# A change to a kernel

A Trainium2 kernel in raw Bass for eight cores. Each change is traced through the code before it is run; then its result is given, and at the end why.

## The inputs

From the reference program:

~~~python
kernel_name = 'mk_recurrent_d1_jaxref_1024_1e9bef'
~~~

The reference program's inputs, by name, type and shape, before any split over the cores:

~~~text
L0_attn_x: float32 [16, 2048, 1024]
L0_attn_Wq: float32 [1024, 1024]
L0_attn_Wk: float32 [1024, 1024]
L0_attn_Wv: float32 [1024, 2048]
L0_attn_Wg: float32 [1024, 2048]
L0_attn_Wo: float32 [2048, 1024]
L0_attn_gn_weight: float32 [512]
L0_ffn_w_gate: int32 [3072, 1024]
L0_ffn_w_up: int32 [3072, 1024]
L0_ffn_w_down: int32 [1024, 3072]
~~~

## The kernel

This version passes the check below. Parts that the changes do not touch are left out, as marked.

~~~python
import numpy as np
import ml_dtypes
import concourse.bass as bass
import concourse.mybir as mybir
from concourse.bass_utils import run_bass_kernel_spmd
BF = ml_dtypes.bfloat16
F32 = mybir.dt.float32
BF16 = mybir.dt.bfloat16
I32 = mybir.dt.int32
AF = mybir.ActivationFunctionType
ALU = mybir.AluOpType
NCORE = 8
SEQ = 2
T = 2048
D = 1024
H = 4
DV = 512
KC = D // 128
HID = 3072
HM = HID // 128
NB = 4
NCH = 16
EPS = 1e-5
Q127 = 1.0 / 127.0
SQRT2 = 1.4142135623730951
MAGIC = float(0x5F3759DF)
GAMMAS = [1.0 - 2.0 ** (-5.0 - h) for h in range(H)]
GC = [g ** 128 for g in GAMMAS]
class Sem:
    def __init__(self, nc, name):
        self.h = nc.alloc_semaphore(name)
        self.n = 0
class Lane:
    def __init__(self):
        self.q = []
        self.seen = {}
    def wait(self, *toks):
        for tok in toks:
            if tok is None:
                continue
            sem, v = tok
            if v <= 0 or self.seen.get(sem, 0) >= v:
                continue
            self.seen[sem] = v
            self.q.append((None, sem, v))
    def do(self, fn, sem=None, k=1):
        self.q.append((fn, sem, k))
        if sem is None:
            return None
        sem.n += k
        return (sem, sem.n)
    def replay(self, eng):
        for fn, sem, k in self.q:
            if fn is None:
                eng.wait_ge(sem.h, k)
            else:
                ins = fn(eng)
                if sem is not None:
                    ins.then_inc(sem.h, k)
def _host_consts():
    f = np.arange(128, dtype=np.float64)
    inv_freq = 1.0 / (10000.0 ** (2.0 * f / 256.0))
    ang = np.outer(inv_freq, np.arange(T, dtype=np.float64))
    cosb = np.cos(ang).astype(BF)
    sinb = np.sin(ang).astype(BF)
    j = np.arange(128)
    idm = np.zeros((128, 256), dtype=np.float64)
    idm[:, 0:128] = np.eye(128)
    idm[:, 128:256] = (j[None, :] >= j[:, None])
    sml = np.zeros((128, 8), dtype=np.float64)
    for h in range(H):
        sml[:, h] = GAMMAS[h] ** (127.0 - j)
        c = GAMMAS[h] ** (j + 1.0) / 16.0
        sml[:, 4 + h] = 1024.0 * EPS / (c * c)
    return cosb, sinb, idm.astype(BF), sml.astype(np.float32)
def build_nc():
    nc = bass.Bass("TRN2", target_bir_lowering=False)
    DT = nc.dram_tensor
    x_d = DT("x", [SEQ * T, D], F32, kind="ExternalInput")
    wq_d = DT("wq", [H, 128, 2048], F32, kind="ExternalInput")
    wk_d = DT("wk", [H, 128, 2048], F32, kind="ExternalInput")
    wv_d = DT("wv", [H, 128, 4096], F32, kind="ExternalInput")
    wg_d = DT("wgt", [H, 128, 4096], F32, kind="ExternalInput")
    wo_d = DT("wo", [128, 16 * D], F32, kind="ExternalInput")
    gn_d = DT("gn", [128, 4], F32, kind="ExternalInput")
    fgw_d = DT("fgw", [HM, 128, D], I32, kind="ExternalInput")
    fuw_d = DT("fuw", [HM, 128, D], I32, kind="ExternalInput")
    fdw_d = DT("fdw", [128, HM * D], I32, kind="ExternalInput")
    cos_d = DT("cosb", [128, T], BF16, kind="ExternalInput")
    sin_d = DT("sinb", [128, T], BF16, kind="ExternalInput")
    idm_d = DT("idm", [128, 256], BF16, kind="ExternalInput")
    sml_d = DT("sml", [128, 8], F32, kind="ExternalInput")
    wgu_bf = DT("wgu_bf", [HM, 128, 2048], BF16, kind="Internal")
    og_sp = DT("og_sp", [SEQ * NCH, 128, 2048], BF16, kind="Internal")
    out_d = DT("out", [SEQ * T, D], F32, kind="ExternalOutput")
    base = (nc.sbuf_base + 31) // 32 * 32
    room = (nc.sbuf_usable_end - base) // 32 * 32
    nc.alloc_sbuf_tensor("arena", [128, room // 2], BF16)
    pos = [base]
    def at(name, cols, dt, offset):
        return nc.alloc_sbuf_tensor_at(name, [128, cols], dt, offset=offset)
    def take(nbytes):
        o = pos[0]
        pos[0] += (nbytes + 31) // 32 * 32
        assert pos[0] <= base + room, (pos[0], base + room)
        return o
    def new(name, cols, dt):
        return at(name, cols, dt, take(cols * (4 if dt == F32 else 2)))
    cos_sb = new("cos_sb", T, BF16)
    sin_sb = new("sin_sb", T, BF16)
    idm_sb = new("idm_sb", 256, BF16)
    sml_sb = new("sml_sb", 8, F32)
    gn_sb = new("gn_sb", 4, F32)
    ss_sb = new("ss_sb", 4, F32)
    st_sb = new("st_sb", 2 * 12, F32)
    mv_sb = new("mv_sb", 2 * 2, F32)
    nl_sb = new("nl_sb", 2 * 4, F32)
    nr_sb = new("nr_sb", 4 * 4, F32)
    xnT = new("xnT", KC * T, BF16)
    o_wo = take(32768)
    wo_sb = at("wo_sb", 16 * D, BF16, o_wo)
    xa = at("xa", 8 * D, F32, o_wo)
    r1 = take(24576)
    wgu = at("wgu", 6 * 2048, BF16, r1)
    r2 = take(49152)
    wd_sb = at("wd_sb", HM * D, BF16, r2)
    WB = []
# ... lines 128 to 133 left out
    BL = []
# ... lines 135 to 139 left out
    ogl = at("ogl", 2 * 2048, BF16, z1)
# ... lines 141 to 148 left out
    ox = [at("ox0", D, F32, z3), at("ox1", D, F32, z2), at("ox2", D, F32, z2 + 4096)]
    z4 = take(4096)
    g2 = at("g2", D, F32, z4)
    atm = at("atm", 2 * 128, BF16, z4)
    dump = at("dump", 512, BF16, z4 + 512)
    st0 = at("st0", 4 * 12, F32, z4 + 1536)
    mv0 = at("mv0", 4 * 2, F32, z4 + 1536 + 256)
    nl0 = at("nl0", 20, F32, z4 + 1536 + 320)
    sg = new("sg", 3 * 512, BF16)
    xl = new("xl", 2 * D, F32)
    xn = new("xn", 2 * D, BF16)
    ring = [nc.alloc_psum_tensor(f"R{i}", [128, 512], F32) for i in range(4)]
    OA = nc.alloc_psum_tensor("OA", [128, 1024], F32)
    U = nc.alloc_psum_tensor("U", [128, 1024], F32)
    S = {n: Sem(nc, n) for n in (
        "pe act dve poolc const gn wo0 "
        "xl0 xl1 xa0 xa1 xa2 xa3 xa4 xa5 xa6 xa7 ox0 ox1 ox2 st0 st1 st2 "
        "ogs0 ogs1 ogs2 ogs3 kt0 kt1 xt0 xt1 xt2 xt3 ogl0 ogl1 cs0 cs1 cs2 cs3 "
        "wgu0 wgu1 wgu2 wgu3 wgu4 wgu5 wdb wdc pc0 pc1 pc2 pc3 "
        "wqA wkA wvA wgA wqB wkB wvB wgB wqC wkC wvC wgC").split()}
    PE, ACT, DVE, POOL, SP = Lane(), Lane(), Lane(), Lane(), Lane()
    sPE, sACT, sDVE, sPC = S["pe"], S["act"], S["dve"], S["poolc"]
    def dma(lane, sem, out, in_):
        return lane.do(lambda e: e.dma_start(out=out, in_=in_), sem, 16)
    def dma_t(sem, out, in_):
        return SP.do(lambda e: e.dma_start_transpose(out=out, in_=in_), sem, 16)
    ring_free = [None] * 4
    ring_i = [0]
    free = {"U": None, ("O", 0): None, ("O", 1): None}
    g2_free = [None]
    w_tok = {}
    w_use = [None] * 3
    xn_tok = {}
    xl_tok, xl_free = [None] * 2, [None] * 2
    xn_free = [None] * 2
    blk_free = [dict(q=None, k=None, v=None, g=None) for _ in range(2)]
    rope_tok, v_tok, g_tok = {}, {}, {}
    rope_last = [None]
    ox_tok, ox_free = [None] * 3, [None] * 3
    kt_tok, kt_free = {}, [None] * 2
    eraw_free = [None] * 2
    t_const = [None]
    gn_tok = [None]
    def consts():
        for o_, i_ in ((idm_sb, idm_d), (sml_sb, sml_d)):
            t_const[0] = dma(SP, S["const"], o_[:, :], i_[:, :])
    def gn_load():
        gn_tok[0] = dma(SP, S["gn"], gn_sb[:, :], gn_d[:, :])
    cs_tok = [None] * NB
    def cs_load(n):
        for o_, i_ in ((cos_sb, cos_d), (sin_sb, sin_d)):
            cs_tok[n] = dma(SP, S[f"cs{n}"], o_[:, n * 512:(n + 1) * 512], i_[:, n * 512:(n + 1) * 512])
    def rsqrt16(lane, sem, tok, v, y, a, z):
        lane.wait(tok)
        t = lane.do(lambda e: e.tensor_scalar(out=y.bitcast(I32), in0=v.bitcast(I32), scalar1=-0.5,
                                              scalar2=MAGIC, op0=ALU.mult, op1=ALU.add), sem)
        for p, q, c in ((y, z, -3.0), (z, y, -12.0)):
            lane.wait(t)
            t = lane.do(lambda e, p=p: e.tensor_scalar(out=a, in0=p, scalar1=p, scalar2=v,
                                                       op0=ALU.mult, op1=ALU.mult), sem)
            lane.wait(t)
            t = lane.do(lambda e, p=p, q=q, c=c: e.tensor_scalar(out=q, in0=a, scalar1=c, scalar2=p,
                                                                 op0=ALU.add, op1=ALU.mult), sem)
        return t
    def ln_load(s, t):
        b = t % 2
        SP.wait(xl_free[b])
        row = s * T + t * 128
        xl_tok[b] = dma(SP, S[f"xl{b}"], xl[:, b * D:(b + 1) * D], x_d[row:row + 128, :])
    def ln_norm(s, t):
# ... lines 219 to 232 left out
        t3 = DVE.do(lambda e: e.tensor_scalar(out=xn[:, b * D:(b + 1) * D], in0=xs,
                                              scalar1=mv_sb[:, b * 2:b * 2 + 1],
                                              scalar2=nl_sb[:, b * 4 + 1:b * 4 + 2],
                                              op0=ALU.subtract, op1=ALU.mult), sDVE)
        xl_free[b] = t3
        return t3
    xa_tok, xa_free = [None] * 8, [None] * 8
    xn0_free = [None] * 8
    def xa_load(t):
        q = t % 8
        SP.wait(xa_free[q])
        xa_tok[q] = dma(SP, S[f"xa{q}"], xa[:, q * D:(q + 1) * D], x_d[t * 128:(t + 1) * 128, :])
    st_last = [None] * 4
    def ln0_stats(t):
        c = t % 4
        xs = xa[:, (t % 8) * D:(t % 8 + 1) * D]
        DVE.wait(xa_tok[t % 8], st_last[c])
        DVE.do(lambda e: e.bn_stats(out=st0[:, c * 12:c * 12 + 6], in_=xs[:, 0:512]))
        t0 = DVE.do(lambda e: e.bn_stats(out=st0[:, c * 12 + 6:c * 12 + 12], in_=xs[:, 512:1024]), sDVE)
        DVE.wait(t0)
        st_last[c] = DVE.do(lambda e: e.bn_aggr(out=mv0[:, c * 2:c * 2 + 2],
                                                in_=st0[:, c * 12:c * 12 + 12]), sDVE)
    def ln0_chain(c0, m):
        v, y, z, a, nb = (nl0[:, o + c0:o + c0 + m] for o in (0, 4, 8, 12, 16))
        mv = mv0[:, 2 * c0:2 * (c0 + m)].rearrange("p (t w) -> p w t", w=2)
        DVE.wait(st_last[c0 + m - 1])
        t = DVE.do(lambda e: e.tensor_scalar(out=v, in0=mv[:, 1, :], scalar1=256.0, scalar2=256.0 * EPS,
                                             op0=ALU.mult, op1=ALU.add), sDVE)
        DVE.wait(t)
        t = DVE.do(lambda e: e.tensor_scalar(out=y.bitcast(I32), in0=v.bitcast(I32), scalar1=-0.5,
                                             scalar2=MAGIC, op0=ALU.mult, op1=ALU.add), sDVE)
        for p, q, k in ((y, z, -3.0), (z, y, -12.0)):
            DVE.wait(t)
            t = DVE.do(lambda e, p=p: e.tensor_mul(out=a, in0=p, in1=p), sDVE)
            DVE.wait(t)
            t = DVE.do(lambda e: e.tensor_mul(out=a, in0=a, in1=v), sDVE)
            DVE.wait(t)
            t = DVE.do(lambda e, p=p, q=q, k=k: e.scalar_tensor_tensor(out=q, in0=a, scalar=k, in1=p,
                                                                       op0=ALU.add, op1=ALU.mult), sDVE)
        DVE.wait(t)
        return DVE.do(lambda e: e.scalar_tensor_tensor(out=nb, in0=mv[:, 0, :], scalar=-1.0, in1=y,
                                                       op0=ALU.mult, op1=ALU.mult), sDVE)
    def ln0_apply(t, t_chain, act):
        c, b = t % 4, t % 8
        xs = xa[:, b * D:(b + 1) * D]
        dst = xn0[:, b * D:(b + 1) * D]
        if not act:
            DVE.wait(t_chain, xn0_free[b])
            tok = DVE.do(lambda e: e.tensor_scalar(out=dst, in0=xs, scalar1=mv0[:, c * 2:c * 2 + 1],
                                                   scalar2=nl0[:, 4 + c:5 + c],
                                                   op0=ALU.subtract, op1=ALU.mult), sDVE)
        else:
            ACT.wait(t_chain, xn0_free[b])
            tok = ACT.do(lambda e: e.activation(out=dst, in_=xs, func=AF.Identity, scale=nl0[:, 4 + c:5 + c],
                                                bias=nl0[:, 16 + c:17 + c]), sACT)
        xa_free[b] = tok
        st_last[c] = tok
        return tok
    def xnT_tile(t):
        return xnT[:, :].rearrange("p (k t) -> p k t", k=KC)[:, :, t * 128:(t + 1) * 128]
    def ln_trans_pe(t, t_norm):
        r = ring_i[0] % 4
        ring_i[0] += 1
        X = ring[r][:, :].bitcast(BF16)
        PE.wait(t_const[0], t_norm, ring_free[r])
        def tr(e):
            for k in range(KC):
                ins = e.transpose(X[:, k * 128:(k + 1) * 128],
                                  xn0[:, t * D + k * 128:t * D + (k + 1) * 128], idm_sb[:, 0:128])
            return ins
        t_pe = PE.do(tr, sPE)
        xn0_free[t % 8] = t_pe
        ACT.wait(t_pe)
        ring_free[r] = ACT.do(lambda e: e.copy(out=xnT_tile(t), in_=X.rearrange("p (k t) -> p k t", k=KC)), sACT)
        xn_tok[(0, t)] = ring_free[r]
    def ln0_trans(t, t_norm):
        b = t % 8
        SP.wait(t_norm)
        xn_tok[(0, t)] = xn0_free[b] = dma_t(S[f"xt{t % 4}"], xnT_tile(t), xn0[:, b * D:(b + 1) * D])
    def ln_trans(s, t, t_norm, t_room):
        b = t % 2
        SP.wait(t_norm, t_room)
        xn_tok[(s, t)] = xn_free[b] = dma_t(S[f"xt{t % 4}"], xnT_tile(t), xn[:, b * D:(b + 1) * D])
    def group(mm, *toks):
        r = ring_i[0] % 4
        ring_i[0] += 1
        PE.wait(ring_free[r], *toks)
        def go(e):
            for k in range(KC):
                l, m = mm(k)
                ins = e.matmul(ring[r][:, :], l, m, start=(k == 0), stop=(k == KC - 1))
            return ins
        return r, PE.do(go, sPE)
    def g_qk(s, bi, which, d):
        h, n = bi // 4, bi % 4
        wi = (0, 1, 2, 1)[h]
        w = WB[wi][which]
        r, tok = group(lambda k: (w[:, k * 256 + d * 128:k * 256 + (d + 1) * 128],
                                  xnT[:, k * T + n * 512:k * T + (n + 1) * 512]),
                       w_tok[(s, h, which)], *(xn_tok[(s, 4 * n + u)] for u in range(4)))
        e0 = which * 1024 + d * 512
        ACT.wait(tok, eraw_free[which])
        t_ev = ACT.do(lambda e: e.copy(out=eraw[:, e0:e0 + 512], in_=ring[r][:, :]), sACT)
        ring_free[r] = t_ev
        if d == 1:
            rope(s, bi, which, t_ev)
    def rope(s, bi, which, t_ev):
        n, sl = bi % 4, bi % 2
        er = eraw[:, which * 1024:(which + 1) * 1024].rearrange("p (d t) -> p d t", d=2)
        c_ = cos_sb[:, n * 512:(n + 1) * 512].unsqueeze(1).to_broadcast([128, 2, 512])
        s_ = sin_sb[:, n * 512:(n + 1) * 512].unsqueeze(1).to_broadcast([128, 2, 512])
        A3 = ropeA[:, :].rearrange("p (d t) -> p d t", d=2)
        B3 = ropeB[:, :].rearrange("p (d t) -> p d t", d=2)
        dst = BL[sl][which]
        DVE.wait(cs_tok[n], t_ev, rope_last[0])
        DVE.do(lambda e: e.tensor_mul(out=A3, in0=er, in1=c_))
        t1 = DVE.do(lambda e: e.tensor_mul(out=B3, in0=er, in1=s_), sDVE)
        eraw_free[which] = t1
        DVE.wait(t1, blk_free[sl]["q" if which == 0 else "k"])
        DVE.do(lambda e: e.tensor_sub(out=dst[:, 0:512], in0=ropeA[:, 0:512], in1=ropeB[:, 512:1024]))
        rope_tok[(s, bi, which)] = DVE.do(
            lambda e: e.tensor_add(out=dst[:, 512:1024], in0=ropeA[:, 512:1024], in1=ropeB[:, 0:512]), sDVE)
        rope_last[0] = rope_tok[(s, bi, which)]
        if which == 1:
            SP.wait(rope_last[0], kt_free[sl], ox_free[0])
            kt_tok[(s, bi)] = dma_t(S[f"kt{sl}"], ktok[:, sl * 1024:(sl + 1) * 1024].rearrange("p (c t) -> p c t", c=8),
                                    dst[:, :])
    def g_vg(s, bi, which, cc):
        h, n, sl = bi // 4, bi % 4, bi % 2
        wi = (0, 1, 2, 1)[h]
        w = WB[wi][which]
        t0 = n * 512 + cc * 128
        r, tok = group(lambda k: (xnT[:, k * T + t0:k * T + t0 + 128], w[:, k * 512:(k + 1) * 512]),
                       w_tok[(s, h, which)], xn_tok[(s, 4 * n + cc)])
        dst = BL[sl][which][:, cc * 512:(cc + 1) * 512]
        if which == 2:
            ACT.wait(t_const[0], tok, blk_free[sl]["v"])
            t_ev = ACT.do(lambda e: e.activation(out=dst, in_=ring[r][:, :], func=AF.Identity,
                                                 scale=sml_sb[:, h:h + 1]), sACT)
            v_tok[(s, bi, cc)] = t_ev
        else:
            ACT.wait(tok, blk_free[sl]["g"])
            t_ev = ACT.do(lambda e: e.activation(out=dst, in_=ring[r][:, :], func=AF.Silu), sACT)
            g_tok[(s, bi, cc)] = t_ev
        ring_free[r] = t_ev
        if which == 3 and cc == 3:
            w_use[wi] = tok
    def proj(s, bi, g):
        if g < 4:
            g_qk(s, bi, g // 2, g % 2)
        else:
            g_vg(s, bi, 2 if g < 8 else 3, g % 4)
    class Ret:
        def __init__(self, s):
            self.s = s
            self.m, self.u, self.o, self.st, self.sq, self.og, self.r = ({} for _ in range(7))
            self.store = [None] * 4
            self.og_room = ox_free[2]
        def where(self, i):
            h, c = i // 16, i % 16
            bi = h * 4 + c // 4
            return h, c, bi, c % 4, bi % 2
        def scores(self, i):
# ... lines 396 to 398 left out
            ring_i[0] += 1
            PE.wait(rope_tok[(self.s, bi, 0)], rope_tok[(self.s, bi, 1)], ring_free[r])
            def sc(e):
                for d in range(2):
                    o = d * 512 + cc * 128
                    ins = e.matmul(ring[r][:, 0:128], kT[:, o:o + 128], qT[:, o:o + 128],
                                   start=(d == 0), stop=(d == 1))
                return ins
            t_at = PE.do(sc, sPE)
            DVE.wait(t_const[0], t_at, self.o.get(i - 2), g2_free[0])
            a = (i % 2) * 128
            self.m[i] = DVE.do(lambda e: e.scalar_tensor_tensor(
# ... lines 411 to 413 left out
        def upd(self, i):
# ... lines 415 to 418 left out
            b = sl * 1024 + cc * 128
            PE.wait(kt_tok[(self.s, bi)], v_tok[(self.s, bi, cc)], free["U"])
            def um(e):
                for d in range(2):
                    ins = e.matmul(U[:, d * 512:(d + 1) * 512], ktok[:, b + d * 512:b + d * 512 + 128],
                                   vt[:, cc * 512:(cc + 1) * 512], start=True, stop=True)
                return ins
            self.u[i] = PE.do(um, sPE)
            if cc == 3 or c == 14:
                kt_free[sl] = self.u[i]
            DVE.wait(self.u[i], self.o.get(i - 1))
            dst, src = Sb[(c + 1) % 2], Sb[c % 2]
            if c == 0:
                self.st[i + 1] = DVE.do(lambda e: e.tensor_copy(out=dst[:, :], in_=U[:, :]), sDVE)
            else:
                DVE.wait(self.st[i])
                self.st[i + 1] = DVE.do(lambda e: e.scalar_tensor_tensor(
                    out=dst[:, :], in0=src[:, :], scalar=float(GC[h]), in1=U[:, :],
                    op0=ALU.mult, op1=ALU.add), sDVE)
            free["U"] = self.st[i + 1]
        def out(self, i):
# ... lines 440 to 442 left out
            ob = (i % 2) * 512
            PE.wait(self.m[i], v_tok[(self.s, bi, cc)], free["O", i % 2])
            if c > 0:
                PE.wait(self.st[i])
            def om(e):
                ins = e.matmul(OA[:, ob:ob + 512], atm[:, a:a + 128], vt[:, cc * 512:(cc + 1) * 512],
                               start=True, stop=(c == 0))
                if c > 0:
                    for d in range(2):
                        o = d * 512 + cc * 128
                        ins = e.matmul(OA[:, ob:ob + 512], qT[:, o:o + 128],
                                       Sb[c % 2][:, d * 512:(d + 1) * 512], start=False, stop=(d == 1))
                return ins
            self.o[i] = PE.do(om, sPE)
            ACT.wait(self.o[i], self.og.get(i - 4), self.sq.get(i - 1), g2_free[0])
            self.sq[i] = ACT.do(lambda e: e.activation(
                out=dump[:, :], in_=OA[:, ob:ob + 512], func=AF.Square, scale=SQRT2,
                accum_out=ss_sb[:, i % 4:i % 4 + 1]), sACT)
            q = i % 4
            POOL.wait(t_const[0], self.sq[i], self.og.get(i - 4))
            v_ = nr_sb[:, 4 * q:4 * q + 1]
            t = POOL.do(lambda e: e.tensor_scalar(
# ... lines 465 to 473 left out
        def gate(self, i):
            h, c, bi, cc, sl = self.where(i)
            gg = BL[sl][3]
            q = i % 4
            DVE.wait(self.r[i], g_tok[(self.s, bi, cc)], self.store[i % 4], self.og_room)
            b, ob = (i % 4) * 512, (i % 2) * 512
            self.og[i] = DVE.do(lambda e: e.scalar_tensor_tensor(
# ... lines 481 to 483 left out
            if cc == 3:
                blk_free[sl]["g"] = self.og[i]
            SP.wait(self.og[i])
            self.store[i % 4] = dma(SP, S[f"ogs{i % 4}"], og_sp[self.s * NCH + c, :, h * 512:(h + 1) * 512],
                                    og[:, b:b + 512])
        def slot(self, j):
            i, part = j // 3, j % 3
            if part == 0:
                if 0 <= i < 64:
                    self.upd(i)
            elif part == 1:
                if 0 <= i + 1 < 64:
                    self.scores(i + 1)
                if 0 <= i - 1 < 64:
                    self.gate(i - 1)
            else:
                if 0 <= i < 64:
                    self.out(i)
    w_src = ((wq_d, "wq"), (wk_d, "wk"), (wv_d, "wv"), (wg_d, "wg"))
    def w_load(s, h, which, j):
        wi = (0, 1, 2, 1)[h]
        src, p = w_src[which]
        POOL.wait(w_use[wi])
        if (s, h) == (0, 2):
            POOL.wait(*xn0_free)
        w_tok[(s, h, which)] = dma(POOL, S[p + "ABC"[wi]], WB[wi][which][:, j * 1024:(j + 1) * 1024],
                                   src[h, :, j * 1024:(j + 1) * 1024])
    def w_pieces(s, h):
        return [(s, h, w, j) for w in ((2, 0, 1, 3) if (s, h) == (0, 0) else (0, 1, 2, 3)) for j in range(4 if w > 1 else 2)]
    pc_tok = [None] * 4
    def precast(m, up):
        q = m // 6
        pc_tok[q] = dma(POOL, S[f"pc{q}"], wgu_bf[m, :, up * 1024:(up + 1) * 1024], (fgw_d, fuw_d)[up][m, :, :])
    wo_tok = [None]
    def wo_load(k):
        POOL.wait(*xa_free)
        wo_tok[0] = dma(POOL, S["wo0"], wo_sb[:, k * D:(k + 1) * D], wo_d[:, k * D:(k + 1) * D])
    def wo_scale():
        POOL.wait(wo_tok[0], gn_tok[0])
        for k in range(16):
            wo_tok[0] = POOL.do(lambda e, k=k: e.tensor_scalar(
                out=wo_sb[:, k * D:(k + 1) * D], in0=wo_sb[:, k * D:(k + 1) * D],
                scalar1=gn_sb[:, k % 4:k % 4 + 1], scalar2=2.0, op0=ALU.mult, op1=ALU.mult), sPC)
    def wd_load(m):
        up = m // 12
        POOL.wait(w_use[1 + up])
        wd_tok[up] = dma(POOL, S["wdc" if up else "wdb"], wd_sb[:, m * D:(m + 1) * D], fdw_d[:, m * D:(m + 1) * D])
    paced = {}
    def pace(s, first, last, fns):
        for n, f in enumerate(fns):
            paced.setdefault((s, first + n * (last - first + 1) // len(fns)), []).append(f)
    for s_ in range(SEQ):
        for h_, first, last in ((1, 2, 11), (2, 18, 27), (3, 30, 37)):
            pace(s_, first, last, [lambda a=a: w_load(*a) for a in w_pieces(s_, h_)])
        pace(s_, 46, 61, [lambda m=m: wd_load(m) for m in range(12, 24)])
    pieces = [lambda m=m, up=up: precast(m, up) for m in range(HM) for up in range(2)]
# ... lines 540 to 552 left out
    def wgu_load(m):
        q = n_wgu[0] % 6
        n_wgu[0] += 1
        SP.wait(wgu_free[q], pc_tok[m // 6])
        wgu_tok[q] = dma(SP, S[f"wgu{q}"], wgu[:, q * 2048:(q + 1) * 2048], wgu_bf[m, :, :])
    def gate_up(s, b, m, up):
        q = m % 6
        w0 = q * 2048 + up * 1024
        r, tok = group(lambda k: (wgu[:, w0 + k * 128:w0 + (k + 1) * 128],
                                  xnT[:, k * T + b * 512:k * T + (b + 1) * 512]),
                       wgu_tok[q])
        g0 = (m % 3) * 512
        if not up:
            ACT.wait(tok, sg_free[m % 3])
            t_ev = ACT.do(lambda e: e.activation(out=sg[:, g0:g0 + 512], in_=ring[r][:, :],
                                                 func=AF.Silu, scale=Q127), sACT)
            ring_free[r] = t_ev
            h_tok["g", m] = t_ev
        else:
            wgu_free[q] = tok
            DVE.wait(tok, h_tok["g", m], f_last[0])
            if b == 0:
                DVE.wait(*(blk_free[m // 12][w] for w in "qkvg"))
# ... lines 576 to 581 left out
    ogl_tok, ogl_free = [None] * 2, [None] * 2
    def ogl_load(s, t, ret):
        q = t % 2
        SP.wait(ogl_free[q], *ret.store)
        ogl_tok[q] = dma_t(S[f"ogl{q}"], ogl[:, q * 2048:(q + 1) * 2048].rearrange("p (c t) -> p c t", c=16),
                           og_sp[s * NCH + t, :, :])
    def ox_load(s, t):
        q = t % 3
        row = s * T + t * 128
        SP.wait(ox_free[q])
        ox_tok[q] = dma(SP, S[f"ox{q}"], ox[q][:, :], x_d[row:row + 128, :])
    def tile_out(s, b, tt):
        t = b * 4 + tt
        PE.wait(free["U"], wd_tok[0], wd_tok[1])
        n_last = [None]
        def fm(e, k):
            for n in range(2):
                ins = e.matmul(U[:, n * 512:(n + 1) * 512],
                               hT[:, k * 512 + tt * 128:k * 512 + (tt + 1) * 128],
                               wd_sb[:, k * D + n * 512:k * D + (n + 1) * 512],
                               start=(k == 0), stop=(k == HM - 1))
            return ins
        for k in range(HM):
            PE.wait(h_tok[k])
            n_last[0] = PE.do(lambda e, k=k: fm(e, k), sPE if k == HM - 1 else None)
        t_f = n_last[0]
        f_last[0] = t_f
        ACT.wait(t_f, g2_free[0])
        t_g = ACT.do(lambda e: e.activation(out=g2[:, :], in_=U[:, :], func=AF.Silu,
                                            scale=Q127 * Q127), sACT)
        free["U"] = t_g
        PE.wait(ogl_tok[t % 2], wo_tok[0], free["O", 0], free["O", 1])
        def sm(e):
            for k in range(16):
                for n in range(2):
                    ins = e.matmul(OA[:, n * 512:(n + 1) * 512],
                                   ogl[:, (t % 2) * 2048 + k * 128:(t % 2) * 2048 + (k + 1) * 128],
                                   wo_sb[:, k * D + n * 512:k * D + (n + 1) * 512],
                                   start=(k == 0), stop=(k == 15))
            return ins
        t_s = PE.do(sm, sPE)
        ogl_free[t % 2] = t_s
        DVE.wait(t_s, t_g)
        t_m = DVE.do(lambda e: e.tensor_mul(out=g2[:, :], in0=g2[:, :], in1=OA[:, :]), sDVE)
        free["O", 0] = free["O", 1] = t_m
        DVE.wait(t_m, ox_tok[t % 3])
        t_a = DVE.do(lambda e: e.tensor_add(out=ox[t % 3][:, :], in0=ox[t % 3][:, :], in1=g2[:, :]), sDVE)
        g2_free[0] = t_a
        SP.wait(t_a)
        row = s * T + t * 128
        ox_free[t % 3] = dma(SP, S[f"st{t % 3}"], out_d[row:row + 128, :], ox[t % 3][:, :])
        return t_f, t_s
    def warm(n):
        PE.wait(t_const[0])
        for _ in range(n):
            PE.do(lambda e: e.matmul(ring[3][:, 0:256], idm_sb[:, 0:128], idm_sb[:, :], start=True, stop=True))
    def order(s):
        qk, v, g = (0, 1, 2, 3), (4, 5, 6, 7), (8, 9, 10, 11)
        if s:
            return [(bi, x) for bi in range(16) for x in qk + v + g]
        first = [(0, v), (0, qk), (1, v), (0, g), (1, qk), (1, g)]
        for bi in (2, 3):
            first += [(bi, v[:2]), (bi, qk), (bi, v[2:]), (bi, g)]
        first += [(bi, qk + v + g) for bi in range(4, 16)]
        return [(bi, x) for bi, xs in first for x in xs]
    ln_tok = {}
    def ln0_pair(t):
        ln0_stats(t)
        ln0_stats(t + 1)
        ln_tok["c"] = ln0_chain(t % 4, 2)
    def apply0(t, act):
        ln_tok[t] = ln0_apply(t, ln_tok["c"], act)
    for t in (0, 1):
        xa_load(t)
    consts()
    for t in (2, 3, 4, 5):
        xa_load(t)
    cs_load(0)
    for t in (6, 7):
        xa_load(t)
    cs_load(1)
    for n, a_ in enumerate(w_pieces(0, 0)):
        if n in (2, 4, 8):
            POOL.wait(xa_tok[{2: 0, 4: 3, 8: 5}[n]])
        w_load(*a_)
    ACT.wait(t_const[0])
    ACT.do(lambda e: e.activation(out=dump[:, 0:128], in_=idm_sb[:, 0:128], func=AF.Silu))
    warm(32)
    ln0_pair(0)
    apply0(0, False)
    apply0(1, True)
    ln_trans_pe(0, ln_tok[0])
    ln_trans_pe(1, ln_tok[1])
    warm(24)
    ln0_pair(2)
    apply0(2, False)
    apply0(3, True)
    ln0_pair(4)
    for t in range(8, 12):
        xa_load(t)
    cs_load(2)
    cs_load(3)
    gn_load()
    def ln0_step(p):
        if p < 2:
            ln_trans_pe(p + 2, ln_tok[p + 2])
        elif p == 3:
            apply0(4, True)
            apply0(5, True)
        elif p == 5:
            ln0_pair(6)
            apply0(6, False)
        elif p == 7:
            apply0(7, True)
            ln_trans_pe(4, ln_tok[4])
            ln_trans_pe(5, ln_tok[5])
        elif p == 9:
            ln_trans_pe(6, ln_tok[6])
            ln_trans_pe(7, ln_tok[7])
            for t in range(12, 16):
                xa_load(t)
        elif 12 <= p < 40:
            t, n = 8 + 4 * (p // 12 - 1), p % 12
            if p < 24 and n < 4 or p >= 24 and n in (0, 1, 4, 6):
                ln0_stats(t + (n if p < 24 else (0, 1, 4, 6).index(n)))
            elif n == (4 if p < 24 else 7):
                ln_tok["c"] = ln0_chain(0, 4)
            elif n in (8, 10):
                for u in (t + n - 8, t + n - 7):
                    apply0(u, True)
                    ln0_trans(u, ln_tok[u])
    for s in range(SEQ):
        ret = Ret(s)
        for p, (bi, g) in enumerate(order(s)):
            ret.slot(p - 12)
            proj(s, bi, g)
            if s == 0:
                ln0_step(p)
            bi = p // 12
            if p % 12 < 11:
                continue
# ... lines 723 to 728 left out
        for b in range(NB):
            for m in range(HM):
# ... lines 731 to 736 left out
                if b == 0 and 1 <= m < 13:
                    POOL.wait(h_tok["g", m])
                    wd_load(m - 1)
                if s == 0 and b == 0 and m == 13:
                    wo_scale()
                if m == 18:
                    if b == 0:
                        ogl_free[0] = ogl_free[1] = ret.o[63]
                        SP.wait(rope_tok[(s, 15, 0)], rope_tok[(s, 15, 1)], *ret.store)
                    ogl_load(s, 4 * b, ret)
                    ogl_load(s, 4 * b + 1, ret)
# ... lines 748 to 770 left out
        if s + 1 < SEQ:
# ... lines 772 to 774 left out
            w_use[1] = w_use[2] = f_last[0]
            DVE.wait(ox_free[1])
    SP.wait(*ox_free)
    with nc.Block() as blk:
        @blk.sync
        def _(e):
            SP.replay(e)
        @blk.tensor
        def _(e):
            PE.replay(e)
        @blk.scalar
        def _(e):
            ACT.replay(e)
        @blk.vector
        def _(e):
            DVE.replay(e)
        @blk.gpsimd
        def _(e):
            POOL.replay(e)
    return nc
_NC_CACHE = None
def kernel(L0_attn_x, L0_attn_Wq, L0_attn_Wk, L0_attn_Wv, L0_attn_Wg,
# ... lines 797 to 801 left out
    C = np.ascontiguousarray
    x = f32(L0_attn_x)
    def heads(w, n):
        return C(f32(w).reshape(KC, 128, H, n).transpose(2, 1, 0, 3).reshape(H, 128, KC * n))
    wq, wk = heads(L0_attn_Wq, 256), heads(L0_attn_Wk, 256)
    wv, wg = heads(L0_attn_Wv, 512), heads(L0_attn_Wg, 512)
    wo = C(f32(L0_attn_Wo).reshape(16, 128, D).transpose(1, 0, 2).reshape(128, 16 * D))
    gn = C(f32(L0_attn_gn_weight).reshape(4, 128).T)
    def ffn(w):
        return C(i32(w).reshape(HM, 128, KC, 128).transpose(0, 3, 2, 1).reshape(HM, 128, D))
    fgw, fuw = ffn(L0_ffn_w_gate), ffn(L0_ffn_w_up)
    fdw = C(i32(L0_ffn_w_down).T.reshape(HM, 128, D).transpose(1, 0, 2).reshape(128, HM * D))
    cosb, sinb, idm, sml = _host_consts()
    if _NC_CACHE is None:
        _NC_CACHE = build_nc()
    nc = _NC_CACHE
    in_maps = []
    for c in range(NCORE):
        in_maps.append({
            "x": C(x[c * SEQ:(c + 1) * SEQ].reshape(SEQ * T, D)),
            "wq": wq, "wk": wk, "wv": wv, "wgt": wg, "wo": wo, "gn": gn,
            "fgw": fgw, "fuw": fuw, "fdw": fdw,
            "cosb": cosb, "sinb": sinb, "idm": idm, "sml": sml,
        })
    res = run_bass_kernel_spmd(nc, in_maps, core_ids=list(range(NCORE)))
    outs = [r["out"].reshape(SEQ, T, D) for r in res.results]
    return np.concatenate(outs, axis=0)
~~~

## The check

Each version is built for the chip and then run in the instruction-level simulator with its race detector on. The run must end, and the outputs must be finite and agree with the reference within bounds. A version can fail by a data race, a semaphore race, a deadlock, NaN or inf, wrong values, a read of memory that it has not written, or a refusal by the build. The simulator fills memory that was never written with NaN and refuses most reads of bytes that still belong to an earlier tile.

## Change 1, to the kernel above

~~~diff
--- before.py
+++ after.py
@@ -88,8 +88,7 @@
     fdw_d = DT("fdw", [128, HM * D], I32, kind="ExternalInput")
     cos_d = DT("cosb", [128, T], BF16, kind="ExternalInput")
     sin_d = DT("sinb", [128, T], BF16, kind="ExternalInput")
-    idm_d = DT("idm", [128, 256], BF16, kind="ExternalInput")
-    sml_d = DT("sml", [128, 8], F32, kind="ExternalInput")
+    cst_d = DT("cst", [128, 272], BF16, kind="ExternalInput")
     wgu_bf = DT("wgu_bf", [HM, 128, 2048], BF16, kind="Internal")
     og_sp = DT("og_sp", [SEQ * NCH, 128, 2048], BF16, kind="Internal")
     out_d = DT("out", [SEQ * T, D], F32, kind="ExternalOutput")
@@ -108,8 +107,10 @@
         return at(name, cols, dt, take(cols * (4 if dt == F32 else 2)))
     cos_sb = new("cos_sb", T, BF16)
     sin_sb = new("sin_sb", T, BF16)
-    idm_sb = new("idm_sb", 256, BF16)
-    sml_sb = new("sml_sb", 8, F32)
+    o_cst = take(544)
+    cst_sb = at("cst_sb", 272, BF16, o_cst)
+    idm_sb = at("idm_sb", 256, BF16, o_cst)
+    sml_sb = at("sml_sb", 8, F32, o_cst + 512)
     gn_sb = new("gn_sb", 4, F32)
     ss_sb = new("ss_sb", 4, F32)
     st_sb = new("st_sb", 2 * 12, F32)
@@ -161,7 +162,7 @@
     OA = nc.alloc_psum_tensor("OA", [128, 1024], F32)
     U = nc.alloc_psum_tensor("U", [128, 1024], F32)
     S = {n: Sem(nc, n) for n in (
-        "pe act dve poolc const gn wo0 "
+        "pe act dve poolc const gn wo0 w0 w1 w2 w3 w4 w5 w6 w7 w8 w9 w10 w11 "
         "xl0 xl1 xa0 xa1 xa2 xa3 xa4 xa5 xa6 xa7 ox0 ox1 ox2 st0 st1 st2 "
         "ogs0 ogs1 ogs2 ogs3 kt0 kt1 xt0 xt1 xt2 xt3 ogl0 ogl1 cs0 cs1 cs2 cs3 "
         "wgu0 wgu1 wgu2 wgu3 wgu4 wgu5 wdb wdc pc0 pc1 pc2 pc3 "
@@ -190,14 +191,14 @@
     t_const = [None]
     gn_tok = [None]
     def consts():
-        for o_, i_ in ((idm_sb, idm_d), (sml_sb, sml_d)):
-            t_const[0] = dma(SP, S["const"], o_[:, :], i_[:, :])
+        t_const[0] = dma(SP, S["const"], cst_sb[:, :], cst_d[:, :])
     def gn_load():
         gn_tok[0] = dma(SP, S["gn"], gn_sb[:, :], gn_d[:, :])
     cs_tok = [None] * NB
     def cs_load(n):
         for o_, i_ in ((cos_sb, cos_d), (sin_sb, sin_d)):
             cs_tok[n] = dma(SP, S[f"cs{n}"], o_[:, n * 512:(n + 1) * 512], i_[:, n * 512:(n + 1) * 512])
+        return cs_tok[n]
     def rsqrt16(lane, sem, tok, v, y, a, z):
         lane.wait(tok)
         t = lane.do(lambda e: e.tensor_scalar(out=y.bitcast(I32), in0=v.bitcast(I32), scalar1=-0.5,
@@ -242,6 +243,7 @@
         q = t % 8
         SP.wait(xa_free[q])
         xa_tok[q] = dma(SP, S[f"xa{q}"], xa[:, q * D:(q + 1) * D], x_d[t * 128:(t + 1) * 128, :])
+        return xa_tok[q]
     st_last = [None] * 4
     def ln0_stats(t):
         c = t % 4
@@ -252,26 +254,17 @@
         DVE.wait(t0)
         st_last[c] = DVE.do(lambda e: e.bn_aggr(out=mv0[:, c * 2:c * 2 + 2],
                                                 in_=st0[:, c * 12:c * 12 + 12]), sDVE)
-    def ln0_chain(c0, m):
-        v, y, z, a, nb = (nl0[:, o + c0:o + c0 + m] for o in (0, 4, 8, 12, 16))
-        mv = mv0[:, 2 * c0:2 * (c0 + m)].rearrange("p (t w) -> p w t", w=2)
-        DVE.wait(st_last[c0 + m - 1])
-        t = DVE.do(lambda e: e.tensor_scalar(out=v, in0=mv[:, 1, :], scalar1=256.0, scalar2=256.0 * EPS,
-                                             op0=ALU.mult, op1=ALU.add), sDVE)
-        DVE.wait(t)
-        t = DVE.do(lambda e: e.tensor_scalar(out=y.bitcast(I32), in0=v.bitcast(I32), scalar1=-0.5,
-                                             scalar2=MAGIC, op0=ALU.mult, op1=ALU.add), sDVE)
-        for p, q, k in ((y, z, -3.0), (z, y, -12.0)):
-            DVE.wait(t)
-            t = DVE.do(lambda e, p=p: e.tensor_mul(out=a, in0=p, in1=p), sDVE)
-            DVE.wait(t)
-            t = DVE.do(lambda e: e.tensor_mul(out=a, in0=a, in1=v), sDVE)
-            DVE.wait(t)
-            t = DVE.do(lambda e, p=p, q=q, k=k: e.scalar_tensor_tensor(out=q, in0=a, scalar=k, in1=p,
-                                                                       op0=ALU.add, op1=ALU.mult), sDVE)
-        DVE.wait(t)
-        return DVE.do(lambda e: e.scalar_tensor_tensor(out=nb, in0=mv[:, 0, :], scalar=-1.0, in1=y,
-                                                       op0=ALU.mult, op1=ALU.mult), sDVE)
+    def ln0_chain(t, act):
+        c = t % 4
+        y = nl0[:, 4 + c:5 + c]
+        DVE.wait(st_last[c])
+        tok = DVE.do(lambda e: e.tensor_scalar(out=y, in0=mv0[:, 2 * c + 1:2 * c + 2], scalar1=EPS, scalar2=-0.5,
+                                               op0=ALU.add, op1=ALU.mult), sDVE)
+        if act:
+            DVE.wait(tok)
+            tok = DVE.do(lambda e: e.scalar_tensor_tensor(out=nl0[:, 16 + c:17 + c], in0=mv0[:, 2 * c:2 * c + 1],
+                                                          scalar=-1.0, in1=y, op0=ALU.mult, op1=ALU.mult), sDVE)
+        return tok
     def ln0_apply(t, t_chain, act):
         c, b = t % 4, t % 8
         xs = xa[:, b * D:(b + 1) * D]
@@ -313,23 +306,27 @@
         b = t % 2
         SP.wait(t_norm, t_room)
         xn_tok[(s, t)] = xn_free[b] = dma_t(S[f"xt{t % 4}"], xnT_tile(t), xn[:, b * D:(b + 1) * D])
-    def group(mm, *toks):
+    def group(mm, *toks, parts=((0, None),)):
         r = ring_i[0] % 4
         ring_i[0] += 1
         PE.wait(ring_free[r], *toks)
-        def go(e):
-            for k in range(KC):
+        def go(e, k0, k1):
+            for k in range(k0, k1):
                 l, m = mm(k)
                 ins = e.matmul(ring[r][:, :], l, m, start=(k == 0), stop=(k == KC - 1))
             return ins
-        return r, PE.do(go, sPE)
+        for n, (k0, t_w) in enumerate(parts):
+            k1 = parts[n + 1][0] if n + 1 < len(parts) else KC
+            PE.wait(t_w)
+            tok = PE.do(lambda e, k0=k0, k1=k1: go(e, k0, k1), sPE if k1 == KC else None)
+        return r, tok
     def g_qk(s, bi, which, d):
         h, n = bi // 4, bi % 4
         wi = (0, 1, 2, 1)[h]
         w = WB[wi][which]
         r, tok = group(lambda k: (w[:, k * 256 + d * 128:k * 256 + (d + 1) * 128],
                                   xnT[:, k * T + n * 512:k * T + (n + 1) * 512]),
-                       w_tok[(s, h, which)], *(xn_tok[(s, 4 * n + u)] for u in range(4)))
+                       *(xn_tok[(s, 4 * n + u)] for u in range(4)), parts=w_tok[(s, h, which)])
         e0 = which * 1024 + d * 512
         ACT.wait(tok, eraw_free[which])
         t_ev = ACT.do(lambda e: e.copy(out=eraw[:, e0:e0 + 512], in_=ring[r][:, :]), sACT)
@@ -363,7 +360,7 @@
         w = WB[wi][which]
         t0 = n * 512 + cc * 128
         r, tok = group(lambda k: (xnT[:, k * T + t0:k * T + t0 + 128], w[:, k * 512:(k + 1) * 512]),
-                       w_tok[(s, h, which)], xn_tok[(s, 4 * n + cc)])
+                       xn_tok[(s, 4 * n + cc)], parts=w_tok[(s, h, which)])
         dst = BL[sl][which][:, cc * 512:(cc + 1) * 512]
         if which == 2:
             ACT.wait(t_const[0], tok, blk_free[sl]["v"])
@@ -506,10 +503,16 @@
         POOL.wait(w_use[wi])
         if (s, h) == (0, 2):
             POOL.wait(*xn0_free)
-        w_tok[(s, h, which)] = dma(POOL, S[p + "ABC"[wi]], WB[wi][which][:, j * 1024:(j + 1) * 1024],
-                                   src[h, :, j * 1024:(j + 1) * 1024])
+        own = (s, h) == (0, 0)
+        sem = S[f"w{(0, 2, 4, 8)[which] + j}" if own else p + "ABC"[wi]]
+        tok = dma(POOL, sem, WB[wi][which][:, j * 1024:(j + 1) * 1024], src[h, :, j * 1024:(j + 1) * 1024])
+        if own:
+            w_tok.setdefault((s, h, which), []).append((j * (2 if which > 1 else 4), tok))
+        else:
+            w_tok[(s, h, which)] = [(0, tok)]
+        return tok
     def w_pieces(s, h):
-        return [(s, h, w, j) for w in ((2, 0, 1, 3) if (s, h) == (0, 0) else (0, 1, 2, 3)) for j in range(4 if w > 1 else 2)]
+        return [(s, h, w, j) for w in range(4) for j in range(4 if w > 1 else 2)]
     pc_tok = [None] * 4
     def precast(m, up):
         q = m // 6
@@ -611,109 +614,113 @@
                                             scale=Q127 * Q127), sACT)
         free["U"] = t_g
         PE.wait(ogl_tok[t % 2], wo_tok[0], free["O", 0], free["O", 1])
-        def sm(e):
-            for k in range(16):
-                for n in range(2):
-                    ins = e.matmul(OA[:, n * 512:(n + 1) * 512],
-                                   ogl[:, (t % 2) * 2048 + k * 128:(t % 2) * 2048 + (k + 1) * 128],
-                                   wo_sb[:, k * D + n * 512:k * D + (n + 1) * 512],
-                                   start=(k == 0), stop=(k == 15))
-            return ins
-        t_s = PE.do(sm, sPE)
-        ogl_free[t % 2] = t_s
-        DVE.wait(t_s, t_g)
-        t_m = DVE.do(lambda e: e.tensor_mul(out=g2[:, :], in0=g2[:, :], in1=OA[:, :]), sDVE)
-        free["O", 0] = free["O", 1] = t_m
-        DVE.wait(t_m, ox_tok[t % 3])
-        t_a = DVE.do(lambda e: e.tensor_add(out=ox[t % 3][:, :], in0=ox[t % 3][:, :], in1=g2[:, :]), sDVE)
-        g2_free[0] = t_a
-        SP.wait(t_a)
-        row = s * T + t * 128
-        ox_free[t % 3] = dma(SP, S[f"st{t % 3}"], out_d[row:row + 128, :], ox[t % 3][:, :])
+        pieces = [(0, 1024, OA[:, :])]
+        if s == SEQ - 1 and t == NCH - 1:
+            PE.wait(*ring_free)
+            pieces = [(0, 512, OA[:, 0:512]), (512, 256, OA[:, 512:768]), (768, 256, ring[0][:, 0:256])]
+        for c0, w, bank in pieces:
+            c1 = c0 + w
+            def sm(e, c0=c0, w=w, bank=bank):
+                for k in range(16):
+                    for c in range(0, w, 512):
+                        n = min(512, w - c)
+                        ins = e.matmul(bank[:, c:c + n],
+                                       ogl[:, (t % 2) * 2048 + k * 128:(t % 2) * 2048 + (k + 1) * 128],
+                                       wo_sb[:, k * D + c0 + c:k * D + c0 + c + n], start=(k == 0), stop=(k == 15))
+                return ins
+            t_s = PE.do(sm, sPE)
+            ogl_free[t % 2] = t_s
+            DVE.wait(t_s, t_g)
+            t_m = DVE.do(lambda e, c0=c0, c1=c1, bank=bank: e.tensor_mul(out=g2[:, c0:c1], in0=g2[:, c0:c1],
+                                                                         in1=bank), sDVE)
+            free["O", 0] = free["O", 1] = t_m
+            DVE.wait(t_m, ox_tok[t % 3])
+            t_a = DVE.do(lambda e, c0=c0, c1=c1: e.tensor_add(out=ox[t % 3][:, c0:c1], in0=ox[t % 3][:, c0:c1],
+                                                              in1=g2[:, c0:c1]), sDVE)
+            g2_free[0] = t_a
+            SP.wait(t_a)
+            row = s * T + t * 128
+            ox_free[t % 3] = dma(SP, S[f"st{t % 3}"], out_d[row:row + 128, c0:c1], ox[t % 3][:, c0:c1])
         return t_f, t_s
+    t_dump = DVE.do(lambda e: e.memset(dump[:, :], 0.0), sDVE)
     def warm(n):
-        PE.wait(t_const[0])
+        PE.wait(t_dump)
         for _ in range(n):
-            PE.do(lambda e: e.matmul(ring[3][:, 0:256], idm_sb[:, 0:128], idm_sb[:, :], start=True, stop=True))
+            PE.do(lambda e: e.matmul(ring[3][:, 0:256], dump[:, 0:128], dump[:, 0:256], start=True, stop=True))
     def order(s):
         qk, v, g = (0, 1, 2, 3), (4, 5, 6, 7), (8, 9, 10, 11)
         if s:
             return [(bi, x) for bi in range(16) for x in qk + v + g]
-        first = [(0, v), (0, qk), (1, v), (0, g), (1, qk), (1, g)]
+        first = [(0, v), (0, qk[:2]), (1, v), (0, qk[2:]), (0, g), (1, qk), (1, g)]
         for bi in (2, 3):
             first += [(bi, v[:2]), (bi, qk), (bi, v[2:]), (bi, g)]
         first += [(bi, qk + v + g) for bi in range(4, 16)]
         return [(bi, x) for bi, xs in first for x in xs]
     ln_tok = {}
-    def ln0_pair(t):
+    def ln0(t, act):
         ln0_stats(t)
-        ln0_stats(t + 1)
-        ln_tok["c"] = ln0_chain(t % 4, 2)
-    def apply0(t, act):
-        ln_tok[t] = ln0_apply(t, ln_tok["c"], act)
-    for t in (0, 1):
-        xa_load(t)
+        ln_tok[t] = ln0_apply(t, ln0_chain(t, act), act)
+    stream = []
+    def in_turn(lane, fn):
+        if len(stream) > 3:
+            lane.wait(stream[-3])
+        stream.append(fn())
+    def x_turn(*ts):
+        for t in ts:
+            in_turn(SP, lambda: xa_load(t))
+    def w_turn(which, *js):
+        for j in js:
+            in_turn(POOL, lambda: w_load(0, 0, which, j))
+    def cs_turn(*ns):
+        for n in ns:
+            in_turn(SP, lambda: cs_load(n))
+    x_turn(0, 1)
     consts()
-    for t in (2, 3, 4, 5):
-        xa_load(t)
-    cs_load(0)
-    for t in (6, 7):
-        xa_load(t)
-    cs_load(1)
-    for n, a_ in enumerate(w_pieces(0, 0)):
-        if n in (2, 4, 8):
-            POOL.wait(xa_tok[{2: 0, 4: 3, 8: 5}[n]])
-        w_load(*a_)
-    ACT.wait(t_const[0])
-    ACT.do(lambda e: e.activation(out=dump[:, 0:128], in_=idm_sb[:, 0:128], func=AF.Silu))
-    warm(32)
-    ln0_pair(0)
-    apply0(0, False)
-    apply0(1, True)
+    x_turn(2, 3)
+    w_turn(2, 0, 1, 2, 3)
+    w_turn(0, 0, 1)
+    x_turn(4, 5)
+    cs_turn(0)
+    x_turn(6, 7)
+    w_turn(1, 0, 1)
+    w_turn(3, 0, 1, 2, 3)
+    cs_turn(1)
+    x_turn(8, 9, 10, 11)
+    ACT.wait(t_dump)
+    ACT.do(lambda e: e.activation(out=sg[:, 0:128], in_=dump[:, 0:128], func=AF.Silu))
+    warm(50)
+    ln0(0, True)
     ln_trans_pe(0, ln_tok[0])
+    warm(10)
+    ln0(1, True)
     ln_trans_pe(1, ln_tok[1])
-    warm(24)
-    ln0_pair(2)
-    apply0(2, False)
-    apply0(3, True)
-    ln0_pair(4)
-    for t in range(8, 12):
-        xa_load(t)
-    cs_load(2)
-    cs_load(3)
-    gn_load()
+    ln0(2, True)
+    ln0(3, True)
     def ln0_step(p):
         if p < 2:
             ln_trans_pe(p + 2, ln_tok[p + 2])
         elif p == 3:
-            apply0(4, True)
-            apply0(5, True)
-        elif p == 5:
-            ln0_pair(6)
-            apply0(6, False)
-        elif p == 7:
-            apply0(7, True)
-            ln_trans_pe(4, ln_tok[4])
-            ln_trans_pe(5, ln_tok[5])
-        elif p == 9:
-            ln_trans_pe(6, ln_tok[6])
-            ln_trans_pe(7, ln_tok[7])
-            for t in range(12, 16):
-                xa_load(t)
-        elif 12 <= p < 40:
-            t, n = 8 + 4 * (p // 12 - 1), p % 12
-            if p < 24 and n < 4 or p >= 24 and n in (0, 1, 4, 6):
-                ln0_stats(t + (n if p < 24 else (0, 1, 4, 6).index(n)))
-            elif n == (4 if p < 24 else 7):
-                ln_tok["c"] = ln0_chain(0, 4)
-            elif n in (8, 10):
-                for u in (t + n - 8, t + n - 7):
-                    apply0(u, True)
-                    ln0_trans(u, ln_tok[u])
+            ln0(4, True)
+            ln0(5, False)
+        elif p == 4:
+            ln0(6, True)
+            ln0(7, False)
+        if 4 <= p < 8:
+            ln_trans_pe(p, ln_tok[p])
+        elif p == 11:
+            cs_turn(2, 3)
+            x_turn(12, 13, 14, 15)
+            gn_load()
+        elif 12 <= p < 36 and p % 12 in (1, 3, 5, 7):
+            t = 8 + 4 * (p // 12 - 1) + (p % 12) // 2
+            ln0(t, True)
+            ln0_trans(t, ln_tok[t])
+    late = {15: (-2,), 16: (0,), 17: (1,), 18: (2, 3), 19: (4, 5), 20: (6, 7), 21: (8,), 22: (9, 10), 23: (11,)}
     for s in range(SEQ):
         ret = Ret(s)
         for p, (bi, g) in enumerate(order(s)):
-            ret.slot(p - 12)
+            for j in late.get(p, ()) if s == 0 and p < 24 else (p - 12,):
+                ret.slot(j)
             proj(s, bi, g)
             if s == 0:
                 ln0_step(p)
@@ -812,6 +819,7 @@
     fgw, fuw = ffn(L0_ffn_w_gate), ffn(L0_ffn_w_up)
     fdw = C(i32(L0_ffn_w_down).T.reshape(HM, 128, D).transpose(1, 0, 2).reshape(128, HM * D))
     cosb, sinb, idm, sml = _host_consts()
+    cst = np.concatenate([idm.view(np.uint16), sml.view(np.uint16)], axis=1).view(BF)
     if _NC_CACHE is None:
         _NC_CACHE = build_nc()
     nc = _NC_CACHE
@@ -821,7 +829,7 @@
             "x": C(x[c * SEQ:(c + 1) * SEQ].reshape(SEQ * T, D)),
             "wq": wq, "wk": wk, "wv": wv, "wgt": wg, "wo": wo, "gn": gn,
             "fgw": fgw, "fuw": fuw, "fdw": fdw,
-            "cosb": cosb, "sinb": sinb, "idm": idm, "sml": sml,
+            "cosb": cosb, "sinb": sinb, "cst": cst,
         })
     res = run_bass_kernel_spmd(nc, in_maps, core_ids=list(range(NCORE)))
     outs = [r["out"].reshape(SEQ, T, D) for r in res.results]
~~~

### Trace

1. Hunks in order.
   - `idm_d` and `sml_d` become `cst_d`, 272 BF16 columns.
   - SBUF gets `cst_sb` with `idm_sb` and `sml_sb` laid over it.
   - Semaphores w0..w11 are added.
   - `consts` becomes one DMA; `cs_load` and `xa_load` return tokens.
   - `ln0_chain` becomes one or two DVE ops on `mv0` and `nl0`.
   - `group` takes `parts`; `g_qk` and `g_vg` pass `w_tok` as a list.
   - `w_load` gives each (0,0) piece its own semaphore.
   - `tile_out` splits the last tile over OA and ring[0].
   - `warm` uses `dump`; `order(0)` changes.
   - The prologue is rewritten around `stream` and `in_turn`.
   - `ln0_step` and the `late` table change; the host packs `cst`.

2. Constants. `take(544)` holds 272*2 bytes. `idm_sb` is bytes 0..511 and `sml_sb` is 512..543. The host concatenates 256 and 16 uint16 columns, which is 272. `t_const` is now (const,16), one DMA of 16. Readers of `idm_sb` and `sml_sb` wait on it. The bytes have a writer and the offset is 4-byte aligned.

3. Weight parts. For q and k a piece of 1024 columns is 4 k-steps of 256, so the starts are 0 and 4. For v and g it is 2 k-steps of 512, with starts 0, 2, 4, 6. The semaphores are q 0-1, k 2-3, v 4-7, g 8-11, all distinct. In `group`, each part does `PE.wait(t_w)`, and only the part with k1 == 8 increments sPE. Start and stop follow the global k. The subscript `S[... if own else p + "ABC"[wi]]` closes after the conditional, so it always yields a Sem. Semaphores by the printed list total 75, under the 256 on the core, of which some are reserved.

4. `warm` and `dump`. `t_dump` is a DVE memset of `dump[:, :]`, bytes z4+512..1535; `st0` starts at z4+1536. PE waits on `t_dump`, and ACT waits on it before writing `sg`. Could `dump` be overwritten by the Square in `out(0)` while PE still reads it? ACT waits `self.o[0]`, a later PE matmul, and the Trainium skill's TensorE page says matmuls complete in program order. That is ordered.

5. `late` and `order(0)`. Positions are v0 at 0-3, q0 at 4-5, v1 at 6-9, k0 at 10-11, g0 at 12-15, block-1 qk at 16-19. `late[15]` = -2 gives i=-1, part 1: `scores(0)`, after rope k at p=11. p=16 gives `upd(0)`, with `kt_tok` set. Slot 4 runs `gate(0)`, whose g token was set at p=12. Slot 10 at p=22 runs `scores(4)`, needing block 1 rope, set by p=19. Slot 11 at p=23 precedes block 2 v at p=24. No key is missing. The bodies of `scores`, `out`, `gate` and `upd` are partly left out; nothing here rests on them.

6. Last tile. PE waits `*ring_free` before ring[0] is used. The pieces are OA bank 0, OA bank 1 and ring[0], so DVE reads one bank while PE writes another. `ox_free` counts all three stores on one semaphore, and the final SP wait takes the full sum. That holds.

7. `ln0_chain` arithmetic. The old chain's first Newton step gives -2*y1, the second 16*y2 over v=256(var+eps), so y = 1/sqrt(var+eps). The new op is `scalar1=EPS, scalar2=-0.5, op0=ALU.add, op1=ALU.mult`, hence y = -0.5*(var+EPS). With variance 1 that is -0.5 where 1 is needed. No later line raises anything to a power. All 16 tiles of sequence 0 are normalised with the wrong sign and size: a certain wrong value, finite.

8. Stream for `xa`. By hand: index 0 x0, 1 x1, 2 x2, 3 x3, 4-7 v pieces, 8-9 q, 10 x4, 11 x5, 12 cs0, 13 x6, 14 x7, 15-16 k, 17-20 g, 21 cs1, 22 x8, then x9, x10, x11. `x_turn(8, 9, 10, 11)` is traced before `ln0(0, True)`. `SP.wait(xa_free[q])` with q=0 therefore sees None, and `wait` skips None. The old code called `xa_load(8)` after `apply0(0..3)`, and that wait has gone.

9. What follows for readers? `xa_tok[0]` is now (xa0, 32), so `ln0_stats(0)` waits for both loads and reads tile 8. Tile 0 is never normalised, a second wrong value. The read itself is behind both writes.

10. Are the two writes to `xa[:, 0:D]` ordered? `in_turn` waits `stream[-3]` only if `len(stream) > 3`. Index 4 waits stream[1], index 5 waits stream[2], and so on. Index 3 has len 3 and waits for nothing. So stream[0], the token (xa0,16) of x0, is never waited on. No other line waits on it: the old `POOL.wait(xa_tok[...])` on tile 0 was removed, and DVE takes the value 32. x1 is different: index 4 on POOL waits it, and SP later waits POOL's tokens, so x9 follows x1.

11. Does the shared SP queue order x0 and x8? The Trainium skill's DMA page states that two DMAs through the same engine are not ordered in their writes, and that only the completion semaphore orders them. x0 and x8 write the same 4096 bytes on 128 partitions, with no wait on x0's own token before x8's issue. So a race between these two writes is likely.

12. Deadlock? Each `in_turn` wait points to an earlier stream entry, and x8..x11 wait on no compute, so there is no cycle. x12..x15 at p=11 come after `ln0(4..7)` and take real `xa_free` tokens.

13. Weighing. Two certain value faults exist (the missing root, tile 8 in place of tile 0), seen only when outputs are compared. The x0/x8 write pair is met during the prologue, before any output. The forecast is a data race on `xa` slot 0, with wrong values as the alternative should the detector take same-queue DMAs as ordered.

Verdict before the run: it fails with a data race (chance of passing: 2 in 100).

### Result

The version produced NaN or inf.

~~~text
NonfiniteError: cst has 4 nan elements, 0.011488970588235293%
~~~

## Trying a fix

The message counts 4 NaN elements in `cst`; 0.01149% is 4 of 128*272. `cst = np.concatenate(...).view(BF)` reads each fp32 of `sml` as two bf16 numbers. A low half whose bits 14..7 are all ones with a nonzero rest is a bf16 NaN, though the fp32 is finite. Host packing and the BF16 `cst_d` set it off; step 2 checked only bytes and alignment. A repair must type the bytes so that none is NaN: I32 on all three lines keeps one DMA and 544 bytes. Steps 7 to 9 found faults that this hid: `rsqrt16` restores the root per tile, since `op1=ALU.mult` takes none, and `x_turn(8, 9, 10, 11)` must be traced after `ln0(3, True)` so that `xa_free` holds tokens.

~~~diff
--- before.py
+++ after.py
@@ -89,5 +89,5 @@
     cos_d = DT("cosb", [128, T], BF16, kind="ExternalInput")
     sin_d = DT("sinb", [128, T], BF16, kind="ExternalInput")
-    cst_d = DT("cst", [128, 272], BF16, kind="ExternalInput")
+    cst_d = DT("cst", [128, 136], I32, kind="ExternalInput")
     wgu_bf = DT("wgu_bf", [HM, 128, 2048], BF16, kind="Internal")
     og_sp = DT("og_sp", [SEQ * NCH, 128, 2048], BF16, kind="Internal")
@@ -109,5 +109,5 @@
     sin_sb = new("sin_sb", T, BF16)
     o_cst = take(544)
-    cst_sb = at("cst_sb", 272, BF16, o_cst)
+    cst_sb = at("cst_sb", 136, I32, o_cst)
     idm_sb = at("idm_sb", 256, BF16, o_cst)
     sml_sb = at("sml_sb", 8, F32, o_cst + 512)
@@ -257,8 +257,9 @@
     def ln0_chain(t, act):
         c = t % 4
-        y = nl0[:, 4 + c:5 + c]
+        v, y, z, a = (nl0[:, o + c:o + c + 1] for o in (0, 4, 8, 12))
         DVE.wait(st_last[c])
-        tok = DVE.do(lambda e: e.tensor_scalar(out=y, in0=mv0[:, 2 * c + 1:2 * c + 2], scalar1=EPS, scalar2=-0.5,
-                                               op0=ALU.add, op1=ALU.mult), sDVE)
+        tok = DVE.do(lambda e: e.tensor_scalar(out=v, in0=mv0[:, 2 * c + 1:2 * c + 2], scalar1=256.0,
+                                               scalar2=256.0 * EPS, op0=ALU.mult, op1=ALU.add), sDVE)
+        tok = rsqrt16(DVE, sDVE, tok, v, y, a, z)
         if act:
             DVE.wait(tok)
@@ -686,5 +687,4 @@
     w_turn(3, 0, 1, 2, 3)
     cs_turn(1)
-    x_turn(8, 9, 10, 11)
     ACT.wait(t_dump)
     ACT.do(lambda e: e.activation(out=sg[:, 0:128], in_=dump[:, 0:128], func=AF.Silu))
@@ -697,4 +697,5 @@
     ln0(2, True)
     ln0(3, True)
+    x_turn(8, 9, 10, 11)
     def ln0_step(p):
         if p < 2:
@@ -820,5 +821,5 @@
     fdw = C(i32(L0_ffn_w_down).T.reshape(HM, 128, D).transpose(1, 0, 2).reshape(128, HM * D))
     cosb, sinb, idm, sml = _host_consts()
-    cst = np.concatenate([idm.view(np.uint16), sml.view(np.uint16)], axis=1).view(BF)
+    cst = np.concatenate([idm.view(np.uint16), sml.view(np.uint16)], axis=1).view(np.int32)
     if _NC_CACHE is None:
         _NC_CACHE = build_nc()
~~~

All 136 I32 columns carry the same 544 bytes and cannot be NaN. `rsqrt16` yields 16/sqrt(256*(var+EPS)) in separate `nl0` columns, each step behind a DVE wait. Loads x8..x11 now wait for the applies of tiles 0..3, which need no later SP work, so no cycle arises. The risks are the new group order against left-out lines, overlapping tensors of different dtypes, and detector findings in the new prologue; the printed tokens cover the known hazards. Chance of passing: 82 in 100.

The patched version read memory that it had not written, or went out of bounds.

~~~text
RuntimeError: Attempt to read data for sbuf tensor idm_sb_46 (id: 10) accessed memory that's potentially conflicting with
  - cst_sb_45 (line 100, 
~~~

### A second try, on top of the first

The NaN refusal is gone, so the first cause was right; a second fault, which it hid, shows now. The message, cut after "line 100, ", refuses a read for `idm_sb_46` because its bytes conflict with `cst_sb_45`. `consts` writes all 544 bytes through `cst_sb`, while `transpose` and the mask read them through `idm_sb`, a separate tensor laid over it with `at`. The simulator gives the bytes to the tensor that wrote them, and nothing ever writes `idm_sb`. `sml_sb` at `o_cst + 512` has the same slip. The change's overlay set this off. Writer and readers must share one tensor: bitcast views of `cst_sb` supply that, as `ln_trans_pe` already does for `ring[r]`, and keep the single DMA.

~~~diff
--- before.py
+++ after.py
@@ -110,6 +110,6 @@
     o_cst = take(544)
     cst_sb = at("cst_sb", 136, I32, o_cst)
-    idm_sb = at("idm_sb", 256, BF16, o_cst)
-    sml_sb = at("sml_sb", 8, F32, o_cst + 512)
+    idm_sb = cst_sb[:, :].bitcast(BF16)[:, 0:256]
+    sml_sb = cst_sb[:, :].bitcast(F32)[:, 128:136]
     gn_sb = new("gn_sb", 4, F32)
     ss_sb = new("ss_sb", 4, F32)
~~~

Every reader now names bytes of `cst_sb`, the tensor that the DMA writes. In BF16 columns 0..255 are `idm`; in F32 columns 128..135 start at byte 512 and are `sml`. Printed uses only slice the views, which a bitcast pattern allows. The risk is a left-out use that needs a tensor handle, or a later fault in the new prologue or group order, which the run has barely reached; the tokens traced there look complete. Chance of passing: 83 in 100.

The patched version passed the check.

The run confirms that views of one tensor satisfy the simulator. For `cst` the program moves and reads the same bytes as before, so there the tries only quiet the check; `rsqrt16` and the moved `x_turn` cure faults by reading, but no run tested them alone, and no chip was used. Given up: the one- or two-op `ln0_chain` (now six or seven) and early x8 to x11 loads. "step 2 checked only bytes and alignment": it also checked waits. That "the mask" reads `idm_sb` is a guess at left-out lines.

## Why change 1 failed

Two rules decide the case, and both come from the check. The source of a `dma_start` is judged finite in the dtype of the view through which it is read; the DMA in `consts` reads `cst_d[:, :]` without a bitcast, so as BF16, and the first message shows the result. Most reads must go through the tensor whose write filled the bytes, as the second message shows; sharing an address is not enough.

Before the change `idm_d` was BF16 and `sml_d` F32, and each had its own SBUF tensor of its own type, written and read under one name.

Only the checker objects to these two. Source and destination were both BF16, so by the Trainium skill's DMA page no cast takes place and the DMA is a copy. `sml_sb` would read the right floats. The chip case was not run.

The trace in hindsight. Step 2 stopped short at "The bytes have a writer and the offset is 4-byte aligned." The writer was `cst_sb`, while the readers named `idm_sb` and `sml_sb`: the second try's fault lay in that sentence. It also assumed that bytes under a wrong dtype stay unseen. The `.view(BF)` on `sml` together with the check's clause on NaN raised the question of what values the low halves take. One in 256 exponent patterns is all ones, so about 4 among 1024 arbitrary low halves were to be expected.

Step 13 ranked the race first "before any output" and left the input tensor out.

Steps 7 to 9 found real defects by reading, not run alone. Two points need correction. Step 9 names only tile 8, but `x_turn(8, 9, 10, 11)` replaces `xa_tok` for slots 0 to 3, so tiles 1 to 3 are replaced as well. Step 7's "All 16 tiles" therefore goes too far. The patched version has none of these defects: the root is back, and x8 waits for the apply of tile 0, which waits for x0.

To carry over. When a change packs float32 data into a tensor that is read through a bfloat16 view, check what the halves read as under that dtype, because this check rejected NaN patterns in the packed tensor even though the consumer reads the right floats; and read the packed bytes through views of the tensor that was written, not through another tensor laid over it.
